# A change to a kernel

A Trainium2 kernel in raw Bass. Each change is traced through the code before it is run; then its result is given, and at the end why.

## The inputs

From the reference program:

~~~python
kernel_name = 'mk_macaron_d1_jaxref_r8_64c3c9'
_drawn_inputs = setup_inputs
def setup_inputs(seed: int=0):
    np.random.seed(seed)
    _w = jnp.asarray
    def _L0_attn_setup():
        import jax, jax.numpy as jnp
        import numpy as np
        import math
        DIM = 128
        HEADS = 16
        DIM_K = DIM // HEADS
        SEQ = 256
        def _rope_tables(seq_len, dim):
            pos = jnp.arange(seq_len, dtype=jnp.float32)[:, None]
            freqs = jnp.exp(jnp.arange(0, dim, 2, dtype=jnp.float32) * (-math.log(10000.0) / dim))
            ang = pos * freqs
            return (jnp.cos(ang), jnp.sin(ang))
        def _apply_rope(x, cos, sin):
            even = x[..., ::2]
            odd = x[..., 1::2]
            return jnp.concatenate([even * cos - odd * sin, even * sin + odd * cos], axis=-1)
        key = jax.random.key(seed)
        ks = jax.random.split(key, 6)
        B, S, D = (2, SEQ, DIM)
        scale = 1.0 / math.sqrt(D)
        return {'x': jax.random.normal(ks[0], (B, S, D), dtype=jnp.float32), 'wq': jax.random.normal(ks[1], (D, D), dtype=jnp.float32) * scale, 'wk': jax.random.normal(ks[2], (D, D), dtype=jnp.float32) * scale, 'wv': jax.random.normal(ks[3], (D, D), dtype=jnp.float32) * scale, 'wo_w': jax.random.normal(ks[4], (D, D), dtype=jnp.float32) * scale, 'wo_b': jax.random.normal(ks[5], (D,), dtype=jnp.float32) * 0.01}
    _L0_attn_in = _L0_attn_setup()
    def _L0_ffn_setup():
        import jax, jax.numpy as jnp
        import numpy as np
        E = 16
        K = 4
        B, S, H, I = (4, 128, 128, 256)
        key = jax.random.key(seed)
        k0, k1, k2, k3 = jax.random.split(key, 4)
        scale = 0.02
        return {'hidden_states': jax.random.normal(k0, (B, S, H), jnp.float32), 'router_w': jax.random.normal(k1, (H, E), jnp.float32) * scale, 'router_b': jnp.zeros((E,), jnp.float32), 'w1': jax.random.normal(k2, (E, H, I), jnp.float32) * scale, 'b1': jnp.zeros((E, I), jnp.float32), 'w2': jax.random.normal(k3, (E, I, H), jnp.float32) * scale, 'b2': jnp.zeros((E, H), jnp.float32)}
    _L0_ffn_in = _L0_ffn_setup()
    _d = {'L0_attn_x': _L0_attn_in['x'], 'L0_attn_wq': _L0_attn_in['wq'], 'L0_attn_wk': _L0_attn_in['wk'], 'L0_attn_wv': _L0_attn_in['wv'], 'L0_attn_wo_w': _L0_attn_in['wo_w'], 'L0_attn_wo_b': _L0_attn_in['wo_b'], 'L0_ffn_router_w': _L0_ffn_in['router_w'], 'L0_ffn_router_b': _L0_ffn_in['router_b'], 'L0_ffn_w1': _L0_ffn_in['w1'], 'L0_ffn_b1': _L0_ffn_in['b1'], 'L0_ffn_w2': _L0_ffn_in['w2'], 'L0_ffn_b2': _L0_ffn_in['b2']}
    _x0 = _d['L0_attn_x']
    _d['L0_attn_x'] = jax.random.normal(jax.random.fold_in(jax.random.key(seed), 1), (1, 2048, 128), dtype=_x0.dtype)
    del _x0
    return _d
def setup_inputs(seed=0):
    import zlib
    import numpy as np
    out = dict(_drawn_inputs(seed))
    spreads = {'L0_ffn_router_b': (0.0, 0.1), 'L0_ffn_b1': (0.0, 0.8), 'L0_ffn_b2': (0.0, 0.1)}
    factors = {'L0_attn_wo_b': 4.698, 'L0_ffn_w1': 2.998, 'L0_ffn_w2': 2.694}
    for name, (base, spread) in spreads.items():
        noise = np.random.default_rng([zlib.crc32(name.encode()), seed]).standard_normal(out[name].shape)
        drawn = base * np.exp(spread * noise) if base else spread * noise
        out[name] = jnp.asarray(drawn.astype(out[name].dtype))
    for name, factor in factors.items():
        out[name] = (out[name] * factor).astype(out[name].dtype)
    return out
~~~

## The kernel

This version passes the check below. Parts that the changes do not touch are left out, as marked.

~~~python
from contextlib import ExitStack
import concourse.bass as bass
from concourse import mybir
F32 = mybir.dt.float32
F32R = mybir.dt.float32r
ALU = mybir.AluOpType
ACT = mybir.ActivationFunctionType
AX_X = mybir.AxisListType.X
P = 128
SEQ = 2048
DIM = 128
NT = SEQ // P
BLK = 512
NB = SEQ // BLK
TPB = BLK // P
# ... lines 16 to 19 left out
UNITS = E * HALVES
TURN = 10
HEADS = 16
DK = DIM // HEADS
HG = 4
NG = HEADS // HG
QUAD = 32
ROW_M = 3 * DK
VW = DK + 1
EPS = 1e-5
SCALE = DK ** -0.5
def f32(ap):
    return ap.bitcast(F32)
class Chain:
    def __init__(self, eng, sem):
        self.eng, self.sem, self.n = eng, sem, 0
    def link(self, ins):
        ins.then_inc(self.sem, 1)
        self.n += 1
        self.eng.wait_ge(self.sem, self.n)
# ... lines 40 to 60 left out
def inverse_deviation(nc, dve, chain, mv, var, small, sem_var, sem_sqrt):
    nc.vector.tensor_scalar(var[:], mv[:, :, 1], EPS, None, ALU.add).then_inc(sem_var, 1)
# ... lines 63 to 68 left out
def normalize_block(nc, x_tok, mv, small, h_tok, b, sem_h):
# ... lines 70 to 73 left out
def transpose_block(nc, bank, tok, b, ident, sem):
# ... lines 75 to 77 left out
def ffn_phase(nc, nm, dram, consts, x_tok, st, mv, weights, c_scratch, first, ahead=None):
    w1h, w1l, w2h, w2l, b2h, b2l, rw2 = weights
    ident, identr, onehot, b1, rb = (consts[n] for n in ("ident", "identr", "onehot", "b1", "rb"))
    with ExitStack() as ctx:
        def sb(name, shape, dt=F32):
            return ctx.enter_context(nc.sbuf_tensor(nm + name, shape, dt))
        def pb(name, shape):
            return ctx.enter_context(nc.psum_tensor(nm + name + "_ps", shape, F32))
        def sem(name):
            return ctx.enter_context(nc.semaphore(nm + name))
# ... lines 88 to 110 left out
        acc, aux = pb("acc", [P, BLK]), pb("aux", [P, BLK])
        c2_banks = (cb[:, 0, :], cb[:, 1, :], acc[:], aux[:])
        CH = 1024
        NCH = E * INNER // CH
        if first:
            w1f, w2f = sb("w1f", [P, E * INNER]), sb("w2f", [P, E * INNER])
            b2f, rwf = sb("b2f", [P, DIM]), sb("rwf", [P, E])
            s_x = [sem(f"x{b}") for b in range(NB)]
            s_small = sem("small_in")
            s_w = [[sem(f"w{m + 1}_{c}") for c in range(NCH)] for m in range(2)]
            s_hi, s_small_lo = sem("weights_hi"), sem("small_lo")
            s_wlo, s_rw, s_ahead = sem("weights_lo"), sem("router_zeros"), sem("loaded_ahead")
            wqk, wv = ahead
            onehot_in = yl[0:2 * E, :]
            s_tables, s_onehot, s_hi_last = sem("tables"), sem("onehot_loaded"), sem("weights_hi_last_chunk")
        s_out = sem("out")
        s_dve, s_act = sem("dve_chain"), sem("act_chain")
        s_var, s_sqrt, s_h = sem("var"), sem("sqrt"), sem("h_tok")
        s_tp, s_hh, s_hl = sem("h_transposed"), sem("hh"), sem("hl")
        s_lg, s_lm, s_ex, s_c2 = sem("logits"), sem("logits_less_max"), sem("exp"), sem("c2")
        s_ctp, s_c2T = sem("c2_transposed"), sem("c2T")
        s_mid, s_gelu, s_cb, s_gc = sem("mid"), sem("gelu"), sem("cb"), sem("gc")
        s_ghi, s_glo, s_down, s_acc = sem("gh"), sem("gl"), sem("down"), sem("acc_copied")
        s_yt, s_xn = sem("y_transposed"), sem("x_new")
        s_lt, s_ltc, s_init = sem("logits_T"), sem("logits_T_copied"), sem("init")
        s_cT, s_callt = sem("cT"), sem("c_stored")
        s_call = [sem(f"c_spread{n}") for n in range(4)]
        s_stats, s_aggr, s_mv = sem("stats"), sem("aggregated"), sem("mean_var")
        SLOTS = 4
        block = ctx.enter_context(nc.Block())
        def by_tensor_engine(b, u):
            return isinstance(b, int) and b == 0 and u < TURN
        @block.sync
        def _(sp):
            if first:
                xv = dram["x"].rearrange("(t p) d -> p t d", p=P)
                for b in range(NB):
                    sp.dma_start(x_tok[:, b * TPB:(b + 1) * TPB, :], xv[:, b * TPB:(b + 1) * TPB, :]).then_inc(s_x[b], 16)
                epc = CH // INNER
                for c in range(NCH):
                    sp.dma_start(w1f[:, c * CH:(c + 1) * CH].rearrange("p (e i) -> p e i", i=INNER),
                                 dram["w1"][c * epc:(c + 1) * epc].rearrange("e p i -> p e i")).then_inc(s_w[0][c], 16)
                    sp.dma_start(w2f[:, c * CH:(c + 1) * CH].rearrange("p (e t h) -> p e t h", t=HALVES, h=DIM),
                                 dram["w2"][c * epc:(c + 1) * epc].rearrange("e (t p) h -> p e t h", p=P)).then_inc(s_w[1][c], 16)
                for dst, src in ((wqk[:], "wqk"), (wv[:], "wv")):
                    sp.dma_start(dst, dram[src]).then_inc(s_ahead, 16)
                sp.wait_ge(s_ahead, 16 * 2)
            for b in range(NB):
                sp.wait_ge(s_cT, b + 1)
                sp.dma_start(c_scratch[b], cT[:, b * BLK:(b + 1) * BLK]).then_inc(s_callt, 16)
            sp.wait_ge(s_callt, 16 * NB)
            sp.sem_inc(s_call[0], 16)
            def step(b, u):
# ... lines 164 to 166 left out
                sp.wait_ge(s_gc, b * UNITS + u - 6)
                row = c_scratch[b, e] if isinstance(b, int) else c_scratch[bass.ds(b, 1), e].squeeze(0)
                sp.dma_start(c_all[:, e % 4, :], row.partition_broadcast(P)).then_inc(s_call[e % 4], 16)
            blocks_loop(sp, step)
        @block.gpsimd
        def _(pool):
# ... lines 173 to 178 left out
            nc.gpsimd.memset(c2[:], 0.0).then_inc(s_init, 1)
            nc.gpsimd.memset(first_e[:], 1.0).then_inc(s_init, 1)
            if not first:
                ov = dram["out"].rearrange("(t p) d -> p t d", p=P)
                for b in range(NB):
                    pool.wait_ge(s_xn, b + 1)
                    pool.dma_start(ov[:, b * TPB:(b + 1) * TPB, :], x_tok[:, b * TPB:(b + 1) * TPB, :]).then_inc(s_out, 16)
                pool.wait_ge(s_out, 16 * NB)
            if first:
                for c in range(NCH):
                    for m, (dst, src, hi) in enumerate(((w1l, w1f, w1h), (w2l, w2f, w2h))):
# ... lines 190 to 196 left out
                        nc.gpsimd.tensor_tensor(dst[:, s], src[:, s], f32(hi[:, s]), ALU.subtract).then_inc(s_wlo, 1)
        @block.scalar
        def _(act):
            if first:
                for dst, src in ((ident[:], "ident"), (b1[:], "b1"), (rb[:], "rb"), (b2f[:], "b2"), (rwf[:], "rw")):
                    act.dma_start(dst, dram[src]).then_inc(s_small, 16)
                act.dma_start(onehot_in, dram["onehot"]).then_inc(s_onehot, 16)
                act.wait_ge(s_small, 16 * 5)
                act.wait_ge(s_rw, 1)
                for dst, src in ((rw2[:, 0:E], rwf[:]), (b2h[:], b2f[:])):
                    nc.scalar.copy(dst, src).then_inc(s_hi, 1)
# ... lines 208 to 235 left out
            def gelu(b, u):
                act.wait_ge(s_mid, b * UNITS + u + 1)
                nc.scalar.activation(g[:, u % 2, :], mid[:, u % 4, :], ACT.Gelu,
                                     bias=b1[:, u % UNITS:u % UNITS + 1]).then_inc(s_gelu, 1)
# ... lines 240 to 268 left out
        def _(dve):
            ch = Chain(dve, s_dve)
# ... lines 271 to 275 left out
            if first:
                dve.wait_ge(s_hi, 2)
                nc.vector.tensor_tensor(rw2[:, E:2 * E], rwf[:], f32(rw2[:, 0:E]), ALU.subtract).then_inc(s_small_lo, 1)
                nc.vector.tensor_tensor(b2l[:], b2f[:], f32(b2h[:]), ALU.subtract).then_inc(s_small_lo, 1)
            inverse_deviation(nc, dve, ch, mv, var, small, s_var, s_sqrt)
            normalize_block(nc, x_tok, mv, small, h_tok, 0, s_h)
            for b in range(NB):
# ... lines 283 to 286 left out
                nc.vector.tensor_tensor(hl[:, s], mid[:, b, :], f32(hh[:, s]), ALU.subtract).then_inc(s_hl, 1)
            dve.wait_ge(s_init, 2)
# ... lines 289 to 297 left out
            nc.vector.tensor_tensor(lg[:], lg[:], top8[:, :, 0:1].to_broadcast([P, NT, E]),
                                    ALU.subtract).then_inc(s_lm, 1)
# ... lines 300 to 317 left out
            nc.vector.tensor_tensor(c_lo.bitcast(F32R), cw, c_hi, ALU.subtract).then_inc(s_c2, 1)
            dve.sem_inc(s_glo, SLOTS)
            def gate(b, u):
# ... lines 321 to 330 left out
                nc.vector.tensor_tensor(gc[:, u % 4, :], g[:, u % 2, :], spread_c, ALU.mult).then_inc(s_gc, 1)
            def step(b, u):
# ... lines 333 to 336 left out
                if finishing:
                    finish_wait(b - 1, FINISH.index(u))
                dve.wait_ge(s_ghi, U + 1)
                dve.wait_ge(s_down, U + 1)
                nc.vector.tensor_tensor(gl[:, u % 4, :], gc[:, u % 4, :], f32(gh[:, u % 4, :]),
                                        ALU.subtract).then_inc(s_glo, 1)
                if finishing:
                    finish(b - 1, FINISH.index(u))
            FINISH = (5, 6, 7, 9)
            def finish_wait(b, part):
                if part == 0 or first:
                    dve.wait_ge((s_yt, s_xn, s_stats, s_aggr)[part], b + 1)
            def finish(b, part):
                if part == 0:
                    nc.vector.tensor_tensor(block_tiles(x_tok, b), block_tiles(x_tok, b), aux[:].rearrange("p (t d) -> p t d", d=DIM),
                                            ALU.add).then_inc(s_xn, 1)
                elif first:
                    if part == 3:
                        nc.vector.tensor_copy(block_tiles(mv, b), mv_b[:]).then_inc(s_mv, 1)
                        return
                    for t in range(TPB):
                        if part == 1:
                            last = nc.vector.bn_stats(st[:, t, :], tile(x_tok, b * TPB + t))
                        else:
                            last = nc.vector.bn_aggr(mv_b[:, t, :], st[:, t, :])
                    last.then_inc((s_stats, s_aggr)[part - 1], 1)
            gate(0, 0)
            blocks_loop(dve, step)
            for part in range(len(FINISH)):
                finish_wait(NB - 1, part)
                finish(NB - 1, part)
        @block.tensor
        def _(pe):
# ... lines 370 to 399 left out
            def mids(b, u):
# ... lines 401 to 408 left out
                for n, (wp, hp) in enumerate(((w1h, hh), (w1h, hl), (w1l, hh))):
                    mm = nc.tensor.matmul(mid[:, u % 4, :], wp[:, w], hp[:, ts], start=(n == 0), stop=(n == 2))
                mm.then_inc(s_mid, 1)
# ... lines 412 to 421 left out
            for b in range(NB):
                for t in range(TPB):
                    mm = nc.tensor.transpose(c2_banks[b][:, t * P:(t + 1) * P], c2[:, b * TPB + t, :], ident[:])
                mm.then_inc(s_ctp, 1)
# ... lines 426 to 432 left out
            def step(b, u):
# ... lines 434 to 449 left out
                for n, (wp, gp) in enumerate(((w2h, gh), (w2h, gl), (w2l, gh))):
                    mm = nc.tensor.matmul(acc[:], wp[:, w], gp[:, u % 4, :], start=False,
                                          stop=(u == UNITS - 1 and n == 2))
                mm.then_inc(s_down, 1)
# ... lines 454 to 458 left out
            def transpose_y(b):
                pe.wait_ge(s_acc, b + 2)
                for t in range(TPB):
                    mm = nc.tensor.transpose(aux[:, t * P:(t + 1) * P], yT[:, t * P:(t + 1) * P], ident[:])
                mm.then_inc(s_yt, 1)
            blocks_loop(pe, step)
            transpose_y(NB - 1)
def load_queries(sp, qm, s_qm, q_scratch, b, g):
    for h in range(HG):
# ... lines 468 to 474 stand in the diff
        def sb(name, shape, dt=F32):
            return ctx.enter_context(nc.sbuf_tensor(nm + name, shape, dt))
        def sem(name):
            return ctx.enter_context(nc.semaphore(nm + name))
        work = sb("work", [P, 4, BLK])
        h_tok = work[:].rearrange("p a (t d) -> p (a t) d", d=DIM)
        ra, rbm = work[:, 0:2, :], work[:, 2:4, :]
        var, small = sb("var", [P, NT]), sb("small", [P, 5, NT])
        RB = 3
        rope = sb("rope", [P, RB, 2, BLK])
        ones = sb("ones_rows", [P, 1])
# ... lines 486 to 492 stand in the diff
        s_rope = [sem(f"rope{b}") for b in range(NB)]
        s_sel_in, s_sel = [sem(f"sel_loaded{f}") for f in range(4)], sem("sel")
        s_var, s_sqrt, s_h, s_tp, s_hT = sem("var"), sem("sqrt"), sem("h"), sem("tp"), sem("hT")
        s_pj, s_pjr, s_rot, s_rh, s_rl = sem("pj"), sem("pj_read"), sem("rot"), sem("rh"), sem("rl")
# ... lines 497 to 526 stand in the diff
                pool.wait_ge(s_sel_in[f], 16)
                nc.gpsimd.tensor_copy(sel[:, f, :], f32(qs[:, f, :])).then_inc(s_sel, 1)
            for g in range(NG):
                nc.gpsimd.memset(f32(qm[g][:]), 0.0).then_inc(s_zero, 1)
        @block.scalar
        def _(act):
# ... lines 533 to 535 left out
            for b in range(NB):
                act.wait_ge(s_tp, b + 1)
                nc.scalar.copy(hT[:, b * BLK:(b + 1) * BLK], rp[:, b, :]).then_inc(s_hT, 1)
            def high(J):
                act.wait_ge(s_rot, J + 1)
                if J >= 2:
# ... lines 542 to 561 stand in the diff
            inverse_deviation(nc, dve, ch, mv, var, small, s_var, s_sqrt)
# ... lines 563 to 581 stand in the diff
                    dve.wait_ge(s_rp, (J - 1) * NG)
                nc.vector.tensor_tensor(rl[:, J % 2, :], rr[:, J % 2, :], f32(rh[:, J % 2, :]), ALU.subtract).then_inc(s_rl, 1)
# ... lines 584 to 596 stand in the diff
                transpose_block(nc, rp[:, b, :], h_tok, b, ident, s_tp)
                if b == 1:
                    project(0)
# ... lines 600 to 618 stand in the diff
    CHUNKS = SEQ // BLK
    MU = HG * TPB * CHUNKS
    PER = MU // STEPS
    LEAD = 3 * PER
    NGR = NB * NG
    RING = 3
    PROLOGUE = [("max", 0, u) for u in range(MU)] + [("max", 1, u) for u in range(PER)] + [("rows", 0, 0)]
    PROLOGUE += [("max", 1, u) for u in range(PER, LEAD)]
    WINDOW = [[("max", 1 + u // MU, u % MU) for u in range(LEAD + s * PER, LEAD + (s + 1) * PER)] for s in range(STEPS)]
    WINDOW[3].insert(0, ("acc", -1, 0))
    WINDOW[14].insert(0, ("rows", 1, 0))
    FLAT = [item for items in WINDOW for item in items]
    assert len(FLAT) % RING == 0
# ... lines 632 to 637 stand in the diff
        def sem(name):
            return ctx.enter_context(nc.semaphore(nm + name))
        def pb(name, shape):
# ... lines 641 to 646 stand in the diff
        mrows = sb("mrows", [P, BLK], F32R)
        acc_s = sb("acc_s", [P, BLK])
        rden = sb("rden", [P, TPB, HG])
        o_all = hT[:].rearrange("p (t d) -> p t d", d=DIM)
        oT = sb("oT", [P, BLK])
        wo, wob = sb("wo", [P, DIM]), sb("wob", [P, DIM])
        warm = sb("warm", [P, 1])
# ... lines 654 to 660 stand in the diff
        s_mx, s_red, s_mm = sem("max_scores"), sem("max_reduced"), sem("max_chain")
        s_mt, s_mr = sem("max_transposed"), sem("max_rows")
        s_accs, s_at, s_rd, s_o = sem("acc_copied"), sem("acc_transposed"), sem("rden"), sem("o")
        s_ot, s_oc, s_pr = sem("oT"), sem("oT_copied"), sem("projected")
        block = ctx.enter_context(nc.Block())
        def wait(eng, s, value):
            if not (isinstance(value, int) and value <= 0):
                eng.wait_ge(s, value)
        def groups(eng, group):
            group(0, 0, 0)
            with eng.Fori(0, NB - 1) as it:
                for k in range(1, NG + 1):
                    group(it * NG + k, k, it)
            for k in range(1, NG):
                group((NB - 1) * NG + k, k, NB - 1)
        def exists(G):
# ... lines 677 to 684 stand in the diff
                    sp.dma_start(f32(qm[k % NG][rows, h, :]), f32(mrows[rows, :])).then_inc(s_mrow, 16)
            sp.wait_ge(s_mr, 1)
            store_max_rows(0)
            def group(G, k, it):
                if exists(G + 3):
                    wait(sp, s_st, G * 2 * STEPS)
                    load_queries(sp, qm, s_qm, q_scratch, it + (k + 3) // NG, (k + 3) % NG)
                if exists(G + 1):
                    sp.wait_ge(s_mr, G + 2)
                    store_max_rows(k + 1)
            groups(sp, group)
        @block.gpsimd
# ... lines 697 to 702 stand in the diff
                wait(act, s_mt, G + 1)
                wait(act, s_mrow, G * 64)
                nc.scalar.copy(mrows[:], ring[:, bank, :]).then_inc(s_mr, 1)
# ... lines 706 to 715 stand in the diff
                    T = G * STEPS + s
                    if s == 1 and k:
                        copy_acc(G - 1)
                    for pair in range(2):
                        if s == 14 and pair == 0 and exists(G + 1):
                            copy_max_rows(G + 1, place(("rows", 1, 0)) % RING)
                        act.wait_ge(s_st, T * 2 + pair + 1)
                        wait(act, s_pv, T - 1)
                        nc.scalar.activation(probs[:, 2 * (s % 2) + pair, :], st_ps[:, pair, :], ACT.Exp,
                                             scale=SCALE).then_inc(s_exp, 1)
            groups(act, group)
            nc.scalar.activation(warm[:], ident[:, 0:1], ACT.Sqrt)
# ... lines 728 to 734 stand in the diff
                    wait(dve, s_mm, G * 3 - 3)
                dve.wait_ge(s_mx, V + 1)
                nc.vector.tensor_reduce(mpart[:, k % 2, u // CHUNKS, u % CHUNKS:u % CHUNKS + 1], ring[:, bank, :], AX_X, ALU.max).then_inc(s_red, 1)
            def negate_max(G, k):
                dve.wait_ge(s_red, G * MU + MU)
                nc.vector.tensor_reduce(mx[:], mpart[:, k % 2], AX_X, ALU.max).then_inc(s_mm, 1)
                dve.wait_ge(s_mm, G * 3 + 1)
                wait(dve, s_mt, G)
                mf = mfull[:].rearrange("p t (h r) -> p t h r", r=QUAD)
                mq = mx[:].rearrange("p (h t) -> p t h", t=TPB)
                if isinstance(G, int) and G == 0:
                    dve.wait_ge(s_init, 3)
                nc.vector.tensor_scalar(mf[:, :, :, ROW_M], mq, -1.0, None, ALU.mult).then_inc(s_mm, 1)
                dve.wait_ge(s_mm, G * 3 + 2)
                nc.vector.scalar_tensor_tensor(out=mf[:, :, :, ROW_M + 1], in0=mq, scalar=-1.0,
                                               in1=f32(mfull[:]).rearrange("p t (h r) -> p t h r", r=QUAD)[:, :, :, ROW_M],
                                               op0=ALU.mult, op1=ALU.subtract).then_inc(s_mm, 1)
            def normalize(G, k, it):
                b, g = it + k // NG, k % NG
                dve.wait_ge(s_at, G + 1)
                m4 = ring[:, place(("acc", -1, 0)) % RING, :].rearrange("p (t h r) -> p t h r", t=TPB, r=QUAD)
                nc.vector.reciprocal(rden[:], m4[:, :, :, DK]).then_inc(s_rd, 1)
                dve.wait_ge(s_rd, G + 1)
                tiles = slice(b * TPB, (b + 1) * TPB) if isinstance(b, int) else bass.ds(b * TPB, TPB)
                out = o_all[:, tiles, g * HG * DK:(g + 1) * HG * DK].rearrange("p t (h d) -> p t h d", d=DK)
                nc.vector.tensor_tensor(out, m4[:, :, :, 0:DK], rden[:].unsqueeze(3).to_broadcast([P, TPB, HG, DK]),
                                        ALU.mult).then_inc(s_o, 1)
            ch = Chain(dve, s_dve)
            def finish_block(b):
                dve.wait_ge(s_ot, b + 1)
                nc.vector.tensor_copy(oT[:], ring[:, O_BANK, :]).then_inc(s_oc, 1)
                if b == 0:
                    dve.wait_ge(s_in, 32)
                xs = x_tok[:, b * TPB:(b + 1) * TPB, :]
                ch.link(nc.vector.tensor_tensor(xs, xs, wob[:].unsqueeze(1).to_broadcast([P, TPB, DIM]), ALU.add))
                dve.wait_ge(s_pr, b + 1)
                ch.link(nc.vector.tensor_tensor(xs, xs, ring[:, X_BANK, :].rearrange("p (t d) -> p t d", d=DIM), ALU.add))
                block_stats(nc, ch, x_tok, st, mv, b)
            for n, (kind, G, u) in enumerate(PROLOGUE, -len(PROLOGUE)):
                if kind == "max":
# ... lines 775 to 780 stand in the diff
                        kind, ahead, u = item
                        if kind == "acc" and k:
                            normalize(G - 1, k - 1, it)
                        elif kind == "max" and exists(G + ahead):
                            reduce_max(G + ahead, k + ahead, u, place(item) % RING)
                            if u == MU - 1:
# ... lines 787 to 790 left out
            normalize(NGR - 1, NG - 1, NB - 1)
            finish_block(NB - 1)
        @block.tensor
        def _(pe):
            def bank_free(G, n):
                while True:
                    n -= RING
                    if isinstance(G, int) and G * len(FLAT) + n < 0:
                        if n < -len(PROLOGUE):
                            return
                        kind, ahead, u = PROLOGUE[n]
                    else:
                        kind, ahead, u = FLAT[n % len(FLAT)]
# ... lines 804 to 806 left out
                if kind == "max":
                    pe.wait_ge(s_red, (G + ahead) * MU + u + 1)
                elif kind == "rows":
                    pe.wait_ge(s_mr, G + ahead + 1)
                else:
                    wait(pe, s_o, G + ahead + 1)
            def max_scores(G, k, it, u, bank):
                V, g = G * MU + u, k % NG
                h, t, c = u // (TPB * CHUNKS), u // CHUNKS % TPB, u % CHUNKS
                if u == 0:
                    pe.wait_ge(s_qm[g], 64 * (it + k // NG + 1))
                nc.tensor.matmul(ring[:, bank, :], qm[g][:, h, t * P:(t + 1) * P],
                                 kr[:, g, c * BLK:(c + 1) * BLK], start=True, stop=True).then_inc(s_mx, 1)
            def transpose_max(G, bank):
                pe.wait_ge(s_mm, G * 3 + 3)
                for t in range(TPB):
                    mm = nc.tensor.matmul(ring[:, bank, t * P:(t + 1) * P], mfull[:, t, :], identr[:], start=True, stop=True)
                mm.then_inc(s_mt, 1)
            def transpose_acc(G, bank):
                pe.wait_ge(s_accs, G + 1)
                for t in range(TPB):
                    mm = nc.tensor.transpose(ring[:, bank, t * P:(t + 1) * P], acc_s[:, t * P:(t + 1) * P], ident[:])
                mm.then_inc(s_at, 1)
            def scores(G, k, s, head):
                T, g, pair = G * STEPS + s, k % NG, head // 2
                if head % 2 == 0:
                    wait(pe, s_exp, T * 2 + pair - 1)
                mm = nc.tensor.matmul(st_ps[:, pair, head % 2 * BLK:(head % 2 + 1) * BLK], kr[:, g, s * P:(s + 1) * P],
                                      qm[g][:, head, :], start=True, stop=True)
                if head % 2:
                    mm.then_inc(s_st, 1)
            def values(G, k, s):
                g = k % NG
                pe.wait_ge(s_exp, G * 2 * STEPS + 2 * s + 2)
                if s == 0:
                    wait(pe, s_accs, G)
                for h in range(HG):
                    mm = nc.tensor.matmul(acc[QUAD * h:QUAD * h + VW, :], v[:, s, g * HG + h, :],
                                          probs[:, 2 * (s % 2) + h // 2, (h % 2) * BLK:(h % 2 + 1) * BLK],
# ... lines 846 to 866 stand in the diff
                        pe.wait_ge(s_mrow, G * 64 + 64)
                    units = []
                    for item in WINDOW[s]:
                        kind, ahead, u = item
                        n = place(item)
                        if not exists(G + ahead) or (kind == "acc" and k == 0):
                            continue
                        if kind == "max":
# ... lines 875 to 877 left out
                        if kind == "acc":
# ... lines 879 to 895 left out
            def transpose_o(b):
                pe.wait_ge(s_o, (b + 1) * NG)
# ... lines 898 to 900 left out
            def project_out(b):
                pe.wait_ge(s_oc, b + 1)
                for t in range(TPB):
                    mm = nc.tensor.matmul(ring[:, X_BANK, t * P:(t + 1) * P], oT[:, t * P:(t + 1) * P], wo[:],
                                          start=True, stop=True)
                mm.then_inc(s_pr, 1)
# ... lines 907 to 912 left out
def macaron_kernel(nc, dram):
    with ExitStack() as ctx:
        def sb(name, shape, dt=F32):
            return ctx.enter_context(nc.sbuf_tensor(name, shape, dt))
        x_tok = sb("x_tok", [P, NT, DIM])
# ... lines 918 to 921 left out
        consts = {
# ... lines 923 to 926 left out
        st, mv = sb("st", [P, NT, 6]), sb("mv", [P, NT, 2])
        wqk, wv = sb("wqk", [P, 4 * DIM]), sb("wv", [P, DIM])
        c_scratch = [nc.dram_tensor(f"c_scratch{n}", [NB, E, BLK], F32, kind="Internal").ap() for n in range(2)]
        q_scratch = nc.dram_tensor("q_scratch", [NB, NG, P, BLK], F32, kind="Internal").ap()
        ffn_phase(nc, "f1_", dram, consts, x_tok, st, mv, weights, c_scratch[0], first=True, ahead=(wqk, wv))
# ... lines 932 to 941 stand in the diff
    pos = np.arange(SEQ, dtype=np.float32)
    freqs = np.exp(np.arange(0, DIM, 2, dtype=np.float32) * np.float32(-np.log(10000.0) / DIM)).astype(np.float32)
    ang = (freqs[:, None] * pos[None, :]).astype(np.float32)
    cos, sin = np.cos(ang), np.sin(ang)
    rope = np.stack([np.concatenate([cos, cos]), np.concatenate([-sin, sin])], axis=1).astype(np.float32)
# ... lines 947 to 949 left out
    sel = np.zeros((P, 4, NG, HG, QUAD), np.float32)
    rows = (((0, 2)), (1,), (0, 1), (2,))
    for f, thirds in enumerate(rows):
# ... lines 953 to 962 left out
def kernel(L0_attn_x, L0_attn_wq, L0_attn_wk, L0_attn_wv, L0_attn_wo_w, L0_attn_wo_b, L0_ffn_router_w,
# ... lines 964 to 983 left out
    dram = {n: nc.dram_tensor("in_" + n, a.shape, F32, kind="ExternalInput").ap() for n, a in arrays.items()}
    dram["out"] = nc.dram_tensor("out", (SEQ, DIM), F32, kind="ExternalOutput").ap()
# ... lines 986 to 988 left out
~~~

## The check

Each version is built for the chip and then run in the instruction-level simulator with its race detector on. The run must end, and the outputs must be finite and agree with the reference within bounds. A version can fail by a data race, a semaphore race, a deadlock, NaN or inf, wrong values, a read of memory that it has not written, or a refusal by the build. The simulator fills memory that was never written with NaN and refuses most reads of bytes that still belong to an earlier tile. The race detector takes semaphore waits and drains, with what follows from them, as order. Queue order serves between TensorE's matmuls and transposes, except in the row-tile case below; on another engine it does not order a compute instruction's write after an earlier compute instruction's read, whatever the distance. It also counts as data races, when nothing orders them, two engines on one PSUM bank and 32-partition quadrant, reads included; two matmuls from different row tiles of one tiling mode into one bank and quadrant; and two Pool instructions in which different Q7 cores both read or both write the same 16 partitions, the cores being counted from each operand's start partition. A wait on an engine's compute instruction covers its earlier compute instructions. Most reads of SBUF or PSUM bytes last written under another tensor's name are refused, padding included.

## Change 1, to the kernel above

~~~diff
--- before.py
+++ after.py
@@ -468,7 +468,7 @@
         rows = slice(QUAD * h, QUAD * (h + 1))
         src = q_scratch[b, g, rows] if isinstance(b, int) else q_scratch[bass.ds(b, 1), g, rows].squeeze(0)
         sp.dma_start(f32(qm[g][rows, h, :]), src).then_inc(s_qm[g], 16)
-def project_phase(nc, dram, consts, x_tok, mv, kr, hT, wqk, qm, s_qm, q_scratch):
+def project_phase(nc, dram, consts, x_tok, mv, kr, hT, wqk, sel, qm, s_qm, q_scratch):
     nm = "pr_"
     ident = consts["ident"]
     with ExitStack() as ctx:
@@ -486,7 +486,6 @@
         rr = sb("rot", [P, 2, BLK])
         rh, rl = sb("rot_hi", [P, 2, BLK], F32R), sb("rot_lo", [P, 2, BLK], F32R)
         qs = sb("qs", [P, 4, BLK], F32R)
-        sel = sb("sel", [P, 4, NG * P], F32R)
         pj = ctx.enter_context(nc.psum_tensor(nm + "pj", [P, 4, BLK], F32))
         rp = ctx.enter_context(nc.psum_tensor(nm + "rp", [P, 4, BLK], F32))
         s_ones, s_zero, s_dve = sem("ones_loaded"), sem("zeros"), sem("dve_chain")
@@ -497,30 +496,28 @@
         s_rp, s_ev = sem("replicated"), sem("replicated_read")
         s_qst = [sem(f"q_stored{g}") for g in range(NG)]
         block = ctx.enter_context(nc.Block())
+        JOBS = [(0, 1), (0, 0), (1, 1), (2, 1), (3, 1)]
+        QUERIES = JOBS.index((0, 0))
         @block.sync
         def _(sp):
             for f in range(4):
                 sp.dma_start(f32(qs[:, f, :]), dram["sel"][:, f, :]).then_inc(s_sel_in[f], 16)
             sp.dma_start(ones[:], dram["ones_rows"]).then_inc(s_ones, 16)
             def load_rope(b):
-                if b >= RB:
-                    sp.wait_ge(s_pjr, 2 * (b - RB + 1))
+                if b == RB:
+                    sp.wait_ge(s_pjr, 2)
                 sp.dma_start(rope[:, b % RB], dram["rope"][:, :, b * BLK:(b + 1) * BLK]).then_inc(s_rope[b], 16)
             for b in range(RB):
                 load_rope(b)
-            for b in range(NB):
-                for gi in range(NG):
-                    sp.wait_ge(s_ev, (2 * b) * NG + gi + 1)
-                    sp.dma_start(q_scratch[b, gi], f32(qs[:, gi, :])).then_inc(s_qst[gi], 16)
-                if b + RB < NB:
-                    load_rope(b + RB)
-                if b == 0:
-                    for g in range(3):
-                        sp.wait_ge(s_qst[g], 16)
-                        sp.wait_ge(s_zero, g + 1)
-                        load_queries(sp, qm, s_qm, q_scratch, 0, g)
             for gi in range(NG):
-                sp.wait_ge(s_qst[gi], 16 * NB)
+                sp.wait_ge(s_ev, QUERIES * NG + gi + 1)
+                sp.dma_start(q_scratch[0, gi], f32(qs[:, gi, :])).then_inc(s_qst[gi], 16)
+            load_rope(RB)
+            for g in range(3):
+                sp.wait_ge(s_qst[g], 16)
+                sp.wait_ge(s_zero, g + 1)
+                load_queries(sp, qm, s_qm, q_scratch, 0, g)
+            sp.wait_ge(s_qst[3], 16)
         @block.gpsimd
         def _(pool):
             for f in range(4):
@@ -542,20 +539,16 @@
                     act.wait_ge(s_rp, (J - 1) * NG)
                 nc.scalar.copy(rh[:, J % 2, :], rr[:, J % 2, :]).then_inc(s_rh, 1)
             high(0)
-            for b in range(NB):
-                for j in range(2):
-                    J = 2 * b + j
-                    if J + 1 < 2 * NB:
-                        high(J + 1)
-                    for gi in range(NG):
-                        act.wait_ge(s_rp, J * NG + gi + 1)
-                        if j == 0:
-                            if b:
-                                act.wait_ge(s_qst[gi], 16 * b)
-                            nc.scalar.copy(qs[:, gi, :], rp[:, gi, :]).then_inc(s_ev, 1)
-                        else:
-                            nc.scalar.activation(kr[:, gi, b * BLK:(b + 1) * BLK], rp[:, gi, :], ACT.Identity,
-                                                 bias=ones[:, 0:1]).then_inc(s_ev, 1)
+            for J, (b, j) in enumerate(JOBS):
+                if J + 1 < len(JOBS):
+                    high(J + 1)
+                for gi in range(NG):
+                    act.wait_ge(s_rp, J * NG + gi + 1)
+                    if j == 0:
+                        nc.scalar.copy(qs[:, gi, :], rp[:, gi, :]).then_inc(s_ev, 1)
+                    else:
+                        nc.scalar.activation(kr[:, gi, b * BLK:(b + 1) * BLK], rp[:, gi, :], ACT.Identity,
+                                             bias=ones[:, 0:1]).then_inc(s_ev, 1)
         @block.vector
         def _(dve):
             ch = Chain(dve, s_dve)
@@ -563,19 +556,19 @@
             for b in range(NB):
                 normalize_block(nc, x_tok, mv, small, h_tok, b, s_h)
             def rotate(J):
-                b, j = J // 2, J % 2
+                b, n = JOBS[J][0], J % 2
                 dve.wait_ge(s_rope[b], 16)
                 dve.wait_ge(s_pj, J + 1)
-                nc.vector.tensor_tensor(ra[:, j, :], pj[:, 2 * j, :], rope[:, b % RB, 0, :], ALU.mult)
-                nc.vector.tensor_tensor(rbm[:, j, :], pj[:, 2 * j + 1, :], rope[:, b % RB, 1, :], ALU.mult).then_inc(s_pjr, 1)
+                nc.vector.tensor_tensor(ra[:, n, :], pj[:, 2 * n, :], rope[:, b % RB, 0, :], ALU.mult)
+                nc.vector.tensor_tensor(rbm[:, n, :], pj[:, 2 * n + 1, :], rope[:, b % RB, 1, :], ALU.mult).then_inc(s_pjr, 1)
                 dve.wait_ge(s_pjr, J + 1)
                 if J >= 2:
                     dve.wait_ge(s_rl, J - 1)
-                nc.vector.tensor_tensor(rr[:, j, :], ra[:, j, :], rbm[:, j, :], ALU.add).then_inc(s_rot, 1)
+                nc.vector.tensor_tensor(rr[:, n, :], ra[:, n, :], rbm[:, n, :], ALU.add).then_inc(s_rot, 1)
             dve.wait_ge(s_tp, NB)
             rotate(0)
-            for J in range(2 * NB):
-                if J + 1 < 2 * NB:
+            for J in range(len(JOBS)):
+                if J + 1 < len(JOBS):
                     rotate(J + 1)
                 dve.wait_ge(s_rh, J + 1)
                 if J >= 2:
@@ -584,13 +577,13 @@
         @block.tensor
         def _(pe):
             def project(J):
-                b, j = J // 2, J % 2
+                (b, j), n = JOBS[J], J % 2
                 pe.wait_ge(s_hT, b + 1)
                 if J >= 2:
                     pe.wait_ge(s_pjr, J - 1)
                 for m in range(2):
                     w = slice((2 * j + m) * DIM, (2 * j + m + 1) * DIM)
-                    mm = nc.tensor.matmul(pj[:, 2 * j + m, :], wqk[:, w], hT[:, b * BLK:(b + 1) * BLK], start=True, stop=True)
+                    mm = nc.tensor.matmul(pj[:, 2 * n + m, :], wqk[:, w], hT[:, b * BLK:(b + 1) * BLK], start=True, stop=True)
                 mm.then_inc(s_pj, 1)
             for b in range(NB):
                 pe.wait_ge(s_h, b + 1)
@@ -600,19 +593,18 @@
             project(1)
             pe.wait_ge(s_hT, NB)
             pe.wait_ge(s_sel, 4)
-            for J in range(2 * NB):
-                j = J % 2
-                if J + 2 < 2 * NB:
+            for J, (_, j) in enumerate(JOBS):
+                if J + 2 < len(JOBS):
                     project(J + 2)
                 pe.wait_ge(s_rl, J + 1)
                 for gi in range(NG):
                     if J:
                         pe.wait_ge(s_ev, (J - 1) * NG + gi + 1)
                     w = slice(gi * P, (gi + 1) * P)
-                    nc.tensor.matmul(rp[:, gi, :], sel[:, 2 * j, w], rh[:, j, :], start=True, stop=False)
-                    mm = nc.tensor.matmul(rp[:, gi, :], sel[:, 2 * j + 1, w], rl[:, j, :], start=False, stop=True)
+                    nc.tensor.matmul(rp[:, gi, :], sel[:, 2 * j, w], rh[:, J % 2, :], start=True, stop=False)
+                    mm = nc.tensor.matmul(rp[:, gi, :], sel[:, 2 * j + 1, w], rl[:, J % 2, :], start=False, stop=True)
                     mm.then_inc(s_rp, 1)
-def attention_phase(nc, dram, consts, x_tok, st, mv, kr, hT, wv, qm, s_qm, q_scratch):
+def attention_phase(nc, dram, consts, x_tok, st, mv, kr, hT, wqk, wv, sel, qm, s_qm, q_scratch):
     nm = "at_"
     ident, identr = consts["ident"], consts["identr"]
     STEPS = SEQ // P
@@ -632,6 +624,13 @@
     O_BANK, X_BANK = (FLAT.index(("acc", -1, 0)) + 1) % RING, (FLAT.index(("acc", -1, 0)) + 2) % RING
     def place(item):
         return FLAT.index(item)
+    BESIDE = {("v", u): u // TPB for u in range(0, MU, TPB)}
+    for b in range(1, NB):
+        u = (b - 1) * 20
+        BESIDE.update({("project", u + 1): 2 * b - 2, ("project", u + 3): 2 * b - 1, ("raw", u + 5): b, ("high", u + 11): b})
+        BESIDE.update({("row", u + 15 + 2 * g): (b - 1) * NG + g for g in range(NG)})
+    def beside(u, kind):
+        return BESIDE.get((kind, u))
     with ExitStack() as ctx:
         def sb(name, shape, dt=F32):
             return ctx.enter_context(nc.sbuf_tensor(nm + name, shape, dt))
@@ -641,6 +640,7 @@
             return ctx.enter_context(nc.psum_tensor(nm + name + "_ps", shape, F32))
         v = sb("v", [P, NT, HEADS, VW])
         probs = sb("probs", [P, 4, 2 * BLK])
+        rot_hi, rot_lo = sb("rot_hi", [P, BLK], F32R), sb("rot_lo", [P, BLK], F32R)
         mpart = sb("mpart", [P, 2, HG * TPB, CHUNKS])
         mx = sb("mx", [P, HG * TPB])
         mfull = sb("mfull", [P, TPB, P], F32R)
@@ -654,7 +654,13 @@
         st_ps = pb("st", [P, 2, 2 * BLK])
         ring = pb("ring", [P, RING, BLK])
         acc = pb("acc", [P, BLK])
-        s_vp, s_ve, s_dve, s_fin = sem("v_done"), sem("v_copied"), sem("dve_chain"), sem("last_blocks")
+        s_vp, s_ve, s_dve = sem("v_done"), sem("v_copied"), sem("dve_chain")
+        rope = [probs[:, b - 1, :].rearrange("p (m c) -> p m c", c=BLK) for b in range(1, NB)]
+        raw = probs[:, NB - 1, :].rearrange("p (m c) -> p m c", c=BLK)
+        qs = (acc_s, oT)
+        s_rope, s_qpj, s_raw = [sem(f"rope{b}") for b in range(1, NB)], sem("q_projected"), sem("q_copied")
+        s_pool, s_rot, s_rh, s_rl = sem("gpsimd_chain"), sem("rot"), sem("rot_hi"), sem("rot_lo")
+        s_rp, s_ev, s_qst = sem("replicated"), sem("replicated_read"), [sem(f"q_stored{n}") for n in range(2)]
         s_in, s_init = sem("in"), sem("init")
         s_mrow = sem("max_rows_stored")
         s_st, s_exp, s_pv = sem("scores"), sem("exp"), sem("pv")
@@ -677,8 +683,15 @@
             return not isinstance(G, int) or G < NGR
         @block.sync
         def _(sp):
+            for b in range(1, NB):
+                sp.dma_start(rope[b - 1], dram["rope"][:, :, b * BLK:(b + 1) * BLK]).then_inc(s_rope[b - 1], 16)
             for dst, src in ((wo[:], "wo"), (wob[:], "wob")):
                 sp.dma_start(dst, dram[src]).then_inc(s_in, 16)
+            for n in range((NB - 1) * NG):
+                sp.wait_ge(s_ev, n + 1)
+                sp.dma_start(q_scratch[1 + n // NG, n % NG], qs[n % 2][:]).then_inc(s_qst[n % 2], 16)
+            for n in range(2):
+                sp.wait_ge(s_qst[n], 16 * (NB - 1) * NG // 2)
             def store_max_rows(k):
                 for h in range(HG):
                     rows = slice(QUAD * h + ROW_M, QUAD * h + ROW_M + 2)
@@ -697,6 +710,16 @@
         def _(pool):
             nc.gpsimd.memset(f32(mfull[:]), 0.0).then_inc(s_init, 1)
             nc.gpsimd.memset(v[:, :, :, DK:VW], 1.0).then_inc(s_init, 1)
+            ch = Chain(pool, s_pool)
+            for b in range(1, NB):
+                pool.wait_ge(s_rope[b - 1], 16)
+                pool.wait_ge(s_raw, b)
+                ch.link(nc.gpsimd.tensor_tensor(raw, raw, rope[b - 1], ALU.mult))
+                nc.gpsimd.tensor_tensor(raw[:, 0, :], raw[:, 0, :], raw[:, 1, :], ALU.add).then_inc(s_rot, 1)
+                pool.wait_ge(s_rh, b)
+                if b > 1:
+                    pool.wait_ge(s_rp, (b - 1) * NG)
+                nc.gpsimd.tensor_tensor(rot_lo[:], raw[:, 0, :], f32(rot_hi[:]), ALU.subtract).then_inc(s_rl, 1)
         @block.scalar
         def _(act):
             def copy_max_rows(G, bank):
@@ -706,10 +729,29 @@
             def copy_acc(G):
                 wait(act, s_pv, G * STEPS + STEPS)
                 nc.scalar.copy(acc_s[:], acc[:]).then_inc(s_accs, 1)
-            for b in range(NB):
-                act.wait_ge(s_vp, b + 1)
-                nc.scalar.copy(v[:, b * TPB:(b + 1) * TPB, :, 0:DK].rearrange("p t h d -> p (t h) d"),
-                               st_ps[:, b // 2, b % 2 * BLK:(b % 2 + 1) * BLK].rearrange("p (n d) -> p n d", d=DK)).then_inc(s_ve, 1)
+            def prologue_work(u):
+                if (kind := beside(u, "v")) is not None and kind % TPB == TPB - 1:
+                    b = kind // TPB
+                    act.wait_ge(s_vp, b + 1)
+                    nc.scalar.copy(v[:, b * TPB:(b + 1) * TPB, :, 0:DK].rearrange("p t h d -> p (t h) d"),
+                                   acc[:].rearrange("p (n d) -> p n d", d=DK)).then_inc(s_ve, 1)
+                if (b := beside(u, "raw")) is not None:
+                    act.wait_ge(s_qpj, b)
+                    if b > 1:
+                        act.wait_ge(s_rl, b - 1)
+                    nc.scalar.copy(raw, st_ps[:, 1, :].rearrange("p (m c) -> p m c", c=BLK)).then_inc(s_raw, 1)
+                if (b := beside(u, "high")) is not None:
+                    act.wait_ge(s_rot, b)
+                    if b > 1:
+                        act.wait_ge(s_rp, (b - 1) * NG)
+                    nc.scalar.copy(rot_hi[:], raw[:, 0, :]).then_inc(s_rh, 1)
+                if (n := beside(u, "row")) is not None:
+                    act.wait_ge(s_rp, n + 1)
+                    if n >= 2:
+                        act.wait_ge(s_qst[n % 2], 16 * (n // 2))
+                    nc.scalar.copy(qs[n % 2][:].bitcast(F32R), st_ps[:, 0, n % 2 * BLK:(n % 2 + 1) * BLK]).then_inc(s_ev, 1)
+            for u in range(MU):
+                prologue_work(u)
             copy_max_rows(0, (PROLOGUE.index(("rows", 0, 0)) - len(PROLOGUE)) % RING)
             def group(G, k, it):
                 for s in range(STEPS):
@@ -728,7 +770,6 @@
             copy_acc(NGR - 1)
         @block.vector
         def _(dve):
-            nc.vector.memset(acc[:], 0.0).then_inc(s_init, 1)
             def reduce_max(G, k, u, bank):
                 V = G * MU + u
                 if u == 0:
@@ -775,6 +816,8 @@
                     reduce_max(G, G, u, n % RING)
                     if (G, u) == (0, MU - 1):
                         negate_max(0, 0)
+                        dve.wait_ge(s_ve, NB)
+                        nc.vector.memset(acc[:], 0.0).then_inc(s_init, 1)
             def group(G, k, it):
                 for s in range(STEPS):
                     for item in WINDOW[s]:
@@ -846,21 +889,44 @@
                                           start=(s == 0), stop=(s == STEPS - 1), skip_group_check=True)
                 mm.then_inc(s_pv, 1)
             def project_values(t):
-                at = t % (NT // 2) * P
-                mm = nc.tensor.matmul(st_ps[:, t // (NT // 2), at:at + P], hT[:, t * P:(t + 1) * P], wv[:],
+                at = t % TPB * P
+                if t % TPB == 0:
+                    wait(pe, s_ve, t // TPB)
+                mm = nc.tensor.matmul(acc[:, at:at + P], hT[:, t * P:(t + 1) * P], wv[:],
                                       start=True, stop=True)
                 if t % TPB == TPB - 1:
                     mm.then_inc(s_vp, 1)
+            def project_queries(n):
+                b, m = n // 2 + 1, n % 2
+                if m == 0:
+                    wait(pe, s_raw, b - 1)
+                mm = nc.tensor.matmul(st_ps[:, 1, m * BLK:(m + 1) * BLK], wqk[:, m * DIM:(m + 1) * DIM],
+                                      hT[:, b * BLK:(b + 1) * BLK], start=True, stop=True)
+                if m:
+                    mm.then_inc(s_qpj, 1)
+            def replicate(n):
+                pe.wait_ge(s_rl, n // NG + 1)
+                wait(pe, s_ev, n - 1)
+                bank = st_ps[:, 0, n % 2 * BLK:(n % 2 + 1) * BLK]
+                w = slice(n % NG * P, (n % NG + 1) * P)
+                nc.tensor.matmul(bank, sel[:, 0, w], rot_hi[:], start=True, stop=False)
+                nc.tensor.matmul(bank, sel[:, 1, w], rot_lo[:], start=False, stop=True).then_inc(s_rp, 1)
             for n, (kind, G, u) in enumerate(PROLOGUE, -len(PROLOGUE)):
                 bank_free(0, n)
-                if kind == "max" and G == 0 and u % (MU // NT) == 0:
-                    project_values(u // (MU // NT))
+                if kind == "max" and G == 0:
+                    if beside(u, "v") is not None:
+                        project_values(beside(u, "v"))
+                    if beside(u, "project") is not None:
+                        project_queries(beside(u, "project"))
+                    if beside(u, "row") is not None:
+                        replicate(beside(u, "row"))
                 if kind == "rows":
                     transpose_max(0, n % RING)
                 else:
                     max_scores(G, G, 0, u, n % RING)
             pe.wait_ge(s_init, 3)
             pe.wait_ge(s_ve, NB)
+            pe.wait_ge(s_ev, (NB - 1) * NG)
             def group(G, k, it):
                 for s in range(STEPS):
                     if s == 0:
@@ -932,10 +998,11 @@
         with ExitStack() as kv:
             kr = kv.enter_context(nc.sbuf_tensor("kr", [P, NG, SEQ], F32R))
             hT = kv.enter_context(nc.sbuf_tensor("hT", [P, SEQ], F32))
+            sel = kv.enter_context(nc.sbuf_tensor("sel", [P, 4, NG * P], F32R))
             qm = [kv.enter_context(nc.sbuf_tensor(f"qm{g}", [P, HG, BLK], F32R)) for g in range(NG)]
             s_qm = [kv.enter_context(nc.semaphore(f"queries_loaded{g}")) for g in range(NG)]
-            project_phase(nc, dram, consts, x_tok, mv, kr, hT, wqk, qm, s_qm, q_scratch)
-            attention_phase(nc, dram, consts, x_tok, st, mv, kr, hT, wv, qm, s_qm, q_scratch)
+            project_phase(nc, dram, consts, x_tok, mv, kr, hT, wqk, sel, qm, s_qm, q_scratch)
+            attention_phase(nc, dram, consts, x_tok, st, mv, kr, hT, wqk, wv, sel, qm, s_qm, q_scratch)
         ffn_phase(nc, "f2_", dram, consts, x_tok, st, mv, weights, c_scratch[1], first=False)
 def shape_constants(np):
     even, odd = np.arange(0, DIM, 2), np.arange(1, DIM, 2)
~~~

### Trace

1. Diff, in order.
   - `project_phase` takes `sel` as an argument and its own `sel` goes.
   - `JOBS` has five entries in place of eight jobs. Sync stores only block 0's queries, and `load_rope(3)` waits `s_pjr` 2.
   - The ACT, DVE and PE job loops follow `JOBS`, with `n = J % 2` for slots and `j` for the weight kind.
   - `attention_phase` gains `wqk`, `sel`, the `BESIDE` table, `rot_hi`/`rot_lo`, rope and raw views of `probs`, `qs = (acc_s, oT)`, and new semaphores.
   - Sync loads rope and stores 12 query tiles. Pool rotates. ACT gets `prologue_work`.
   - In the DVE block the memset of `acc` moves from the start of the queue to after `negate_max(0, 0)`.
   - PE projects values into `acc`, queries into `st_ps[:, 1]`, and replicates into `st_ps[:, 0]`.
   - `sel` is allocated beside `kr`.

2. Project phase slots. J=0 is (0,1): pj banks 0 and 1, weights columns 2 and 3, `sel` 2 and 3. J=1 is (0,0): banks 2 and 3, columns 0 and 1, `sel` 0 and 1. J=4 is (3,1): banks 0 and 1. `rotate` reads `pj[:, 2 * n, :]` and the next, the banks that `project` wrote. `rh[:, J % 2]` is rewritten at J=2 after `s_rp` reaches 4, which is all of job 0. `rr` at J=2 waits `s_rl` 1, and that subtraction waits `s_rh` 1, so ACT's read is covered too.

3. Rope slot 0. Is it overwritten while still read? `load_rope(3)` waits `s_pjr` 2, and jobs 0 and 1 are the only readers with b=0. `rotate(4)` waits `s_rope[3]`. Sync reaches that load after `s_ev` 8, from job 1. Job 1 needs `rotate(2)` and `project(3)`, neither of which needs rope 3. No cycle arises.

4. Query store of block 0. Sync waits `s_ev` 5, 6, 7, 8 (QUERIES=1), stores tiles, and loads groups 0 to 2 after each `s_qst[g]` 16. `s_qst[3]` is waited last. Group 3 of block 0 is loaded in the attention phase, so its DRAM bytes have landed.

5. Space. Attention adds `sel` at 8192 bytes and the two rot tensors at 4096. The project phase keeps the same total, with `sel` moved out a level. Its own tensors (work 8192, rope 12288, rr 4096, rh and rl 8192, qs 8192) come to about 41 KB. Those of attention (v 9216, probs 16384, rot 4096, mfull, mrows, acc_s and oT 2048 each, wo and wob 1024, others under 1 KB) come to about 39.5 KB. The larger phase is one that already fitted.

6. Prologue beside-work, b=1. PE at u=1 and u=3 fills `st_ps[:, 1]` and raises `s_qpj` to 1. ACT at u=5 copies to `raw`. Pool multiplies with a chain wait, adds, and raises `s_rot` to 1. ACT at u=11 writes `rot_hi`. Pool subtracts after `s_rh` 1. PE at u=15 replicates row 0 after `s_rl` 1. At u=21 PE waits `s_raw` 1 for project 2, which has been met, then replicates row 3 after `s_ev` 2. The middle block (u=21 to 41) and the last (41 to 61) repeat this. ACT meets v copies at u=12, 28, 44 and 60. PE's t=4 at u=16 waits `s_ve` 1, given by ACT's u=12. All of these close.

7. Operand legality. Pool touches only SBUF (`raw`, rope views, rot tensors), as it must: the Trainium skill's PSUM page states that GpSimd cannot reach PSUM. The views are of `probs` itself, so rope DMA, raw copies and reads share one tensor. `probs` is later written by exp, which follows `pe.wait_ge(s_ev, (NB - 1) * NG)` through `s_st`.

8. `qs` reuse. ACT at n=2 waits `s_qst[0]` 16, and at n=11 `s_qst[1]` 80. The last two stores are waited by sync (96 each) before `store_max_rows(0)`. PE's `s_mrow` wait precedes later score work, so `copy_acc` and `finish_block` come after.

9. Moved memset of `acc`. Which waits count it? `s_init` gets two increments from Pool's memsets of `mfull` and `v`, and one from `nc.vector.memset(acc[:], 0.0).then_inc(s_init, 1)`. Waits are PE's `pe.wait_ge(s_init, 3)` and, inside the unchanged `negate_max`, `if isinstance(G, int) and G == 0: dve.wait_ge(s_init, 3)`.

10. Run that on DVE. At (G, u) = (0, 63) the prologue calls `negate_max(0, 0)`: `s_red` 64, the reduce into `mx`, `s_mm` 1, `wait(dve, s_mt, 0)` skipped, then `s_init` 3. Only Pool has incremented, so the semaphore stands at 2. The third increment is the memset placed after the call on this same queue, behind `dve.wait_ge(s_ve, NB)`. The DVE stream is in program order, so it never issues.

11. Could another increment supply the third? The Pool block of this phase prints exactly two, and the sync and ACT blocks print none. The DVE lines left out stand after the prologue. PE itself waits 3. `s_init` is a fresh semaphore of this phase, so nothing carries over.

12. What follows. `s_mm` never reaches 3, so PE's `transpose_max(0, ...)` stops on `pe.wait_ge(s_mm, G * 3 + 3)`, ACT on `s_mt`, and sync on `s_mr` 1. Every engine but Pool is stuck before the end of its section.

13. Does anything fail earlier? The `acc` bank moves between PE and ACT by `s_vp` and `s_ve`, and the halves of `st_ps[:, 0]` by `s_ev` n-1. No race was found in steps 2 to 8, and no illegal operand. The self-wait holds on every schedule. The forecast is a hang in the attention prologue, at the DVE wait on `s_init`.

Verdict before the run: it deadlocks (chance of passing: 2 in 100).

### Result

The version deadlocked.

~~~text
DeadlockException: Deadlock detected!
simulate(): machine quiescent with 25 timeline(s) still parked — deadlock:
  core 0 I-2596: parked on SemWait { wait: SyncWait { sync_type: semaphore, id: 216, ant_name: Some("at_max_rows"), wait_mode: sem_ge_imm, wait_value: Some(1), wait_reg: None }, receive_overhead_ns: 0 }
  core 0 I-2850: parked on SemWait { wait: SyncWait { sync_type: semaphore, id: 215, ant_name: Some("at_max_transposed"), wait_mode: sem_ge_imm, wait_value: Some(1), wait_reg: None }, receive_overhead_ns: 8 }
  core 0 I-4346: parked on SemWait { wait: SyncWait { sync_type: semaphore, id: 207, ant_name: Some("at_init"), wait_mode: sem_ge_imm, wait_value: Some(3), wait_reg: None }, receive_overhead_ns: 7 }
[cut]
~~~

## Trying a fix

Steps 9 to 12 found this fault. I-4346, parked on `at_init` for 3, is the DVE self-wait of step 10. I-2850 on `at_max_transposed` 1 and I-2596 on `at_max_rows` 1 are step 12's ACT and sync. The message is cut.

~~~diff
--- before.py
+++ after.py
@@ -816,7 +816,7 @@
                     reduce_max(G, G, u, n % RING)
                     if (G, u) == (0, MU - 1):
-                        negate_max(0, 0)
                         dve.wait_ge(s_ve, NB)
                         nc.vector.memset(acc[:], 0.0).then_inc(s_init, 1)
+                        negate_max(0, 0)
             def group(G, k, it):
                 for s in range(STEPS):
~~~

The third `s_init` increment now precedes the DVE wait that counts it. `s_ve` 4 comes from ACT's copy at u=60, which needs PE work already issued before the score at u=63, so no new cycle closes. That wait also orders the memset after the last use of `acc` for values, and PE writes `acc` again only after `s_init` 3. The remaining risk is a fault in the later, so far unreached attention work, or in left-out lines. Chance of passing: 88 in 100.

The patched version stopped with an error in the simulator.

~~~text
RuntimeError: Attempt to update semaphore #157 f2_c_spread2 but uncleared and last updated by f1_mean_var
~~~

### A second try, on top of the first

The first fault is gone: the run reaches `f2_` and shows a fault it hid. The first message's ids place attention's 34 semaphores at 190 to 223: `at_init` is the 18th at 207, `at_max_rows` the 27th at 216. The second FFN takes 37, from 224. Its 32nd gets 255 and its 33rd, `f2_c_spread2`, gets 157, whose last user `f1_mean_var` was first of its phase to be released. Likely ids are handed out in turn and reused only past 255, without a clear. Change 1 raised attention from 22 to 34, so 161 are needed over 100 to 255, which holds 156; before it, 149. A repair must save five. One semaphore for attention's rope loads saves two, and one for block 0's query stores three; every use of both is printed.

~~~diff
--- before.py
+++ after.py
@@ -495,5 +495,5 @@
         s_pj, s_pjr, s_rot, s_rh, s_rl = sem("pj"), sem("pj_read"), sem("rot"), sem("rh"), sem("rl")
         s_rp, s_ev = sem("replicated"), sem("replicated_read")
-        s_qst = [sem(f"q_stored{g}") for g in range(NG)]
+        s_qst = sem("q_stored")
         block = ctx.enter_context(nc.Block())
         JOBS = [(0, 1), (0, 0), (1, 1), (2, 1), (3, 1)]
@@ -512,11 +512,10 @@
             for gi in range(NG):
                 sp.wait_ge(s_ev, QUERIES * NG + gi + 1)
-                sp.dma_start(q_scratch[0, gi], f32(qs[:, gi, :])).then_inc(s_qst[gi], 16)
+                sp.dma_start(q_scratch[0, gi], f32(qs[:, gi, :])).then_inc(s_qst, 16)
             load_rope(RB)
+            sp.wait_ge(s_qst, 16 * NG)
             for g in range(3):
-                sp.wait_ge(s_qst[g], 16)
                 sp.wait_ge(s_zero, g + 1)
                 load_queries(sp, qm, s_qm, q_scratch, 0, g)
-            sp.wait_ge(s_qst[3], 16)
         @block.gpsimd
         def _(pool):
@@ -659,5 +658,5 @@
         raw = probs[:, NB - 1, :].rearrange("p (m c) -> p m c", c=BLK)
         qs = (acc_s, oT)
-        s_rope, s_qpj, s_raw = [sem(f"rope{b}") for b in range(1, NB)], sem("q_projected"), sem("q_copied")
+        s_rope, s_qpj, s_raw = sem("rope"), sem("q_projected"), sem("q_copied")
         s_pool, s_rot, s_rh, s_rl = sem("gpsimd_chain"), sem("rot"), sem("rot_hi"), sem("rot_lo")
         s_rp, s_ev, s_qst = sem("replicated"), sem("replicated_read"), [sem(f"q_stored{n}") for n in range(2)]
@@ -685,5 +684,5 @@
         def _(sp):
             for b in range(1, NB):
-                sp.dma_start(rope[b - 1], dram["rope"][:, :, b * BLK:(b + 1) * BLK]).then_inc(s_rope[b - 1], 16)
+                sp.dma_start(rope[b - 1], dram["rope"][:, :, b * BLK:(b + 1) * BLK]).then_inc(s_rope, 16)
             for dst, src in ((wo[:], "wo"), (wob[:], "wob")):
                 sp.dma_start(dst, dram[src]).then_inc(s_in, 16)
@@ -713,5 +712,5 @@
             ch = Chain(pool, s_pool)
             for b in range(1, NB):
-                pool.wait_ge(s_rope[b - 1], 16)
+                pool.wait_ge(s_rope, 16 * (NB - 1))
                 pool.wait_ge(s_raw, b)
                 ch.link(nc.gpsimd.tensor_tensor(raw, raw, rope[b - 1], ALU.mult))
~~~

The total falls to 156, so the last semaphore of the second FFN should get 255 and none is reused. Pool waits for all 48 counts of the three rope loads, and sync for all 64 of the four query stores, so neither shared count can pass early. Both waits depend only on transfers issued before them, so no cycle arises. The count leaves no spare id, and the second FFN's numeric result is still unseen. Chance of passing: 88 in 100.

The patched version passed the check.

The run confirms the forecast for the simulator: both faults are gone, and no chip ran the patched version. It cures them but adds order: `negate_max(0, 0)` waits for the value copies, group 0's load for all four stores, and Pool for all three rope loads. "A repair must save five" is too strong: the printed lines raise none of `s_stats`, `s_aggr` and `s_mv` with `first=False`. They are the last three that the phase creates, and the message refuses an update, so in the likely order of ids saving two would keep every semaphore that the printed lines raise off a used id.

## Why change 1 failed

A wait on a count can be met only by increments that do not stand behind it on its own in-order queue. In the earlier kernel the memset of `acc` came first on DVE, ahead of `negate_max`. A chip would hang as well (not run): the Trainium skill's PSUM page calls VectorE's queue strict FIFO, and its hang page lists an unsatisfiable semaphore wait as a cause.

The second fault has its own rule. The phases run one after another in one kernel, and a semaphore that an earlier phase left with a count cannot serve a later one under a new name uncleared. The message gives that rule. The semaphores of all phases therefore share one budget. Before the change the kernel stayed seven under it. The likely order of handing out ids is read from the ids in the messages, not from printed code, and the totals take it that the left-out lines create no semaphore.

The trace in hindsight. The forecast was right for the first fault. Step 10 decided it, and step 12's waits for ACT and sync agree with the messages. Recounted and holding: `s_mm` 1 against 3, `s_qst` 16, 80 and 96, the v copies at 12, 28, 44 and 60, and the byte sums of step 5. Step 12 is false on where PE stops: `PROLOGUE` puts four `("max", 1, u)` scores before the rows item, and `bank_free` for the fourth wants `s_red` 65 while DVE is stuck at 64, so PE parks there and not on `s_mm` 3. That every engine but Pool is stuck before the end of its section still holds.

The trace missed the second fault. Step 1 notes new semaphores and step 5 adds up bytes, but no step counts semaphores over the phases. The hang hid it. The patched version keeps the data path of steps 2 to 8, so its pass supports them for the simulator. It alters two waits there: step 4's `s_qst` waits of 16 became one of 64, and the rope wait became 48. Step 11 sets aside left-out DVE lines by their position after the prologue.

To carry over. When an instruction that increments a shared counting semaphore is moved later on its queue, recount every wait on that semaphore, above all those on the same engine that now stand before it. When a change adds semaphores, add up those of every phase as well.
